# A change to a kernel

A Trainium2 kernel in raw Bass. Each change is traced through the code before it is run; then its result is given, and at the end why.

## The kernel

This version passes the check below. Lines that stand in the diff are not repeated here, as marked.

~~~python
from contextlib import ExitStack
import numpy as np
import concourse.bass as bass
from concourse import mybir
F32 = mybir.dt.float32
F32R = mybir.dt.float32r
I32 = mybir.dt.int32
ALU = mybir.AluOpType
ACT = mybir.ActivationFunctionType
AX_X = mybir.AxisListType.X
P = 128
D = 128
SEQ = 256
BLK = 512
TILES = BLK // P
SEQS = BLK // SEQ
EXPERTS = 8
CHUNKS = 32
TOPK = 2
GAMMA = 0.984375
EPS = 1e-5
LAG = 6
# ... lines 23 to 35 stand in the diff
    gap = chunk[None, :] - chunk[:, None]
    diag = np.where(gap > 0, GAMMA ** (2.0 * np.maximum(gap, 0)), 0.0)
    off = GAMMA ** (2.0 * (gap + P // 2))
    between = np.concatenate([diag, off, diag], axis=1)
    norm = [np.sqrt(sum(GAMMA ** k for k in range(i + 1))) for i in range(3)]
    within = np.zeros((P, P))
    for s in range(P):
        for c in range(2):
            t = 2 * (s // 2) + c
# ... lines 45 to 53 stand in the diff
        ctx.enter_context(nc.allow_non_contiguous_dma(reason="token ids and gate weights: 4-byte elements"))
        def sb(name, shape, dt=F32):
            return ctx.enter_context(nc.sbuf_tensor(name, shape, dt))
        def sem(name):
            return ctx.enter_context(nc.semaphore(name))
        w1_raw = sb("w1_raw", [P, CHUNKS, P])
        w1_hi = sb("w1_hi", [P, CHUNKS, P], F32R)
        w1_lo = sb("w1_lo", [P, CHUNKS, P], F32R)
        w2_sb = sb("w2_sb", [P, CHUNKS, D])
        wa = sb("wa", [P, 3 * D + EXPERTS])
# ... lines 64 to 90 stand in the diff
        att_abs = sb("att_abs", [P, TILES])
        att_den = sb("att_den", [P, TILES])
        att_rden = sb("att_rden", [P, TILES])
        h_mid = sb("h_mid", [P, 2, TILES, D])
        xT = sb("xT", [P, BLK])
        x_hi = sb("x_hi", [P, 2, BLK], F32R)
        x_lo = sb("x_lo", [P, 2, BLK], F32R)
        top = sb("top", [P, TILES, 8])
        top_rel = sb("top_rel", [P, TILES, TOPK])
        top_exp = sb("top_exp", [P, TILES, TOPK])
        top_sum = sb("top_sum", [P, TILES])
        top_rsum = sb("top_rsum", [P, TILES])
        gate = sb("gate", [P, TOPK, TILES])
        gate_all = sb("gate_all", [P, 2, TOPK, BLK])
        zs = sb("zs", [P, ZBUFS, TOPK, BLK])
        g = sb("g", [P, ZBUFS, TOPK, BLK])
        s = sb("s", [P, SBUFS, BLK])
        yT = sb("yT", [P, BLK])
        o = sb("o", [P, TILES, D])
        z = [ctx.enter_context(nc.psum_tensor(f"z{i}", [P, BLK], F32)) for i in range(ZBUFS)]
# ... lines 111 to 126 stand in the diff
        xT_psum, xT_ok, x_hi_ok, x_lo_ok = sem("xT_psum"), sem("xT_ok"), sem("x_hi_ok"), sem("x_lo_ok")
        logits, top_ok, top_rel_ok, top_exp_ok, top_sum_ok, top_rsum_ok, gate_ok = (
            sem(n) for n in ("logits", "top_ok", "top_rel_ok", "top_exp_ok", "top_sum_ok", "top_rsum_ok", "gate_ok"))
        gate_out, gate_in = sem("gate_out"), sem("gate_in")
        z_ok, zs_ok, g_ok, s_ok = sem("z_ok"), sem("zs_ok"), sem("g_ok"), sem("s_ok")
        mixed, yT_ok, y_psum, o_ok, stored = (sem(n) for n in ("mixed", "yT_ok", "y_psum", "o_ok", "stored"))
        def run_blocks(body_of):
            eng, body = body_of
            body(0, 0)
            body(1, 1)
            with eng.Fori(1, blocks // 2 - 1) as j:
                body(j * 2, 0)
                body(j * 2 + 1, 1)
            body(blocks - 2, 0, rows_left=False)
# ... lines 141 to 146 stand in the diff
            def spread_gate(a, par):
                sp.wait_ge(gate_ok, a + 1)
                sp.dma_start(gate_d[par].rearrange("k (t p) -> p k t", p=P), gate[:]).then_inc(gate_out, 16)
                sp.wait_ge(gate_out, a * 16 + 16)
                if not first(a, 2):
                    sp.wait_ge(zs_ok, a * CHUNKS - CHUNKS)
                sp.dma_start(gate_all[:, par], gate_d[par:par + 1].broadcast_to([P, TOPK, BLK])).then_inc(gate_in, 16)
# ... lines 154 to 173 stand in the diff
            def body(b, par, rows_left=True, front_left=True):
                if not first(b):
                    store(b - 1)
                if front_left:
                    spread_gate(b + 1, 1 - par)
            run_blocks((sp, body))
            store(blocks - 1)
            sp.wait_ge(stored, 16 * blocks)
        @block.gpsimd
        def _(pool):
            def take_ids(a):
                if not first(a, 2):
                    pool.wait_ge(rows_gathered, a * (16 * TILES))
                pool.tensor_copy(ids_now[:], ids[:, bass.ds(a * TILES, TILES)]).then_inc(ids_now_ok, 1)
            def await_ids(a):
                pool.wait_ge(ids_now_ok, a + 1)
# ... lines 190 to 203 stand in the diff
            def add(b, c):
                pool.wait_ge(g_ok, b * CHUNKS + (c + 1))
                if not (first(b) and c < SBUFS):
                    pool.wait_ge(mixed, b * CHUNKS + (c - SBUFS + 1))
                pool.tensor_tensor(s[:, c % SBUFS, :], g[:, c % ZBUFS, 0, :], g[:, c % ZBUFS, 1, :],
                                   ALU.add).then_inc(s_ok, 1)
# ... lines 210 to 229 stand in the diff
                    if rows_left and c == POOL_AT["gather"][0]:
                        await_ids(b + 2)
# ... lines 232 to 261 stand in the diff
                    act.wait_ge(y_psum, b)
                act.activation(yT[:], acc[par][:], ACT.Identity, bias=b2_twice[:, 0:1]).then_inc(yT_ok, 1)
            def gelus(b, c):
                act.wait_ge(zs_ok, b * CHUNKS + (c + 1))
                if not (first(b) and c < ZBUFS):
                    act.wait_ge(s_ok, b * CHUNKS + (c - ZBUFS + 1))
# ... lines 268 to 289 stand in the diff
                    gelus(b, c)
                    if c == ACT_AT["yT"] and not first(b):
# ... lines 292 to 334 stand in the diff
                                             ALU.mult, ALU.add, att_sum[:, n:n + 1]).then_inc(att_in_ok, 1)
                dve.tensor_tensor(att[:, r, :], bank[:, 0:SCORE_W], between[:], ALU.mult).then_inc(att_between, 1)
            def att_norm(a):
                dve.wait_ge(att_in_ok, a * TILES + TILES)
                dve.scalar_tensor_tensor(out=att_abs[:], in0=att_sum[:], scalar=-1.0, in1=att_sum[:],
                                         op0=ALU.mult, op1=ALU.max).then_inc(att_abs_ok, 1)
                dve.wait_ge(att_abs_ok, a + 1)
                dve.tensor_scalar(att_den[:], att_abs[:], 1.0, None, ALU.max).then_inc(att_den_ok, 1)
                dve.wait_ge(att_den_ok, a + 1)
                dve.reciprocal(att_rden[:], att_den[:]).then_inc(att_rden_ok, 1)
                dve.wait_ge(att_rden_ok, a + 1)
                for n in range(TILES):
                    here = att[:, n // 2, diagonal(n)]
                    dve.wait_ge(att_between, a * SEQS + (n // 2 + 1))
                    dve.scalar_tensor_tensor(out=here, in0=att_in[:, n, :], scalar=att_rden[:, n:n + 1], in1=here,
                                             op0=ALU.mult, op1=ALU.add).then_inc(att_ok, 1)
            def residual(a, par):
# ... lines 352 to 364 stand in the diff
            def gates(a):
                dve.wait_ge(top_exp_ok, a + 1)
                dve.tensor_tensor(top_sum[:], top_exp[:, :, 0], top_exp[:, :, 1], ALU.add).then_inc(top_sum_ok, 1)
                dve.wait_ge(top_sum_ok, a + 1)
                dve.reciprocal(top_rsum[:], top_sum[:]).then_inc(top_rsum_ok, 1)
                dve.wait_ge(top_rsum_ok, a + 1)
                if not first(a):
                    dve.wait_ge(gate_out, a * 16)
                dve.tensor_tensor(gate[:], top_exp[:].rearrange("p t k -> p k t"),
                                  top_rsum[:].rearrange("p (o t) -> p o t", o=1).broadcast_to([P, TOPK, TILES]),
                                  ALU.mult).then_inc(gate_ok, 1)
            def finish(b, par):
# ... lines 377 to 383 stand in the diff
                    dve.wait_ge(gate_in, b * 16 + 16)
                dve.wait_ge(z_ok, b * CHUNKS + (c + 1))
                if not (first(b) and c < ZBUFS):
# ... lines 387 to 437 stand in the diff
                        att_seq(a, 1)
                    if front_left and c == DVE_AT["att2"]:
# ... lines 440 to 463 stand in the diff
        def _(te):
            def passes(psum, w_hi, w_lo, m_hi, m_lo):
# ... lines 466 to 527 stand in the diff
                if not (first(b) and c < ZBUFS):
                    te.wait_ge(zs_ok, b * CHUNKS + (c - ZBUFS + 1))
                passes(z[c % ZBUFS][:], w1_hi[:, c, :], w1_lo[:, c, :], x_hi[:, par], x_lo[:, par]).then_inc(z_ok, 1)
            def mix(b, par, c):
                te.wait_ge(s_ok, b * CHUNKS + (c + 1))
                if c == 0 and not first(b, 2):
# ... lines 534 to 556 stand in the diff
                a, nxt = b + 1, 1 - par
                for c in range(CHUNKS):
                    if c == 0:
                        te.wait_ge(x_lo_ok, b + 1)
                    hidden(b, par, c)
                    if c >= LAG:
                        mix(b, par, c - LAG)
                    elif not first(b):
                        mix(b - 1, nxt, CHUNKS + c - LAG)
                    if c == PE_AT["yT"] and not first(b):
                        if front_left:
# ... lines 568 to 591 stand in the diff
            y_turn(blocks - 1, o_ok, blocks - 1)
_INS = ["x", "L0_tok_pe", "L0_attn_W", "L0_attn_b", "L0_ffn_Wg", "L0_ffn_W1", "L0_ffn_b1", "L0_ffn_W2", "L0_ffn_b2"]
def kernel(**inputs):
    import concourse.bacc as bacc
    from concourse.bass_utils import run_bass_kernel_spmd
    nc = bacc.Bacc("TRN2", target_bir_lowering=False, num_devices=1)
    arrays = {f"in_{n}": np.ascontiguousarray(inputs[n]) for n in _INS}
    between, within = attention_factors()
    arrays.update(const_between=between, const_within=within, const_ident=np.eye(P, dtype=np.float32))
# ... lines 601 to 607 stand in the diff
~~~

## The check

Each version is built for the chip and then run in the instruction-level simulator with its race detector on. The run must end, and the outputs must be finite and agree with the reference within bounds. A version can fail by a data race, a semaphore race, a deadlock, NaN or inf, wrong values, a read of memory that it has not written, or a refusal by the build. The simulator fills memory that was never written with NaN and refuses most reads of bytes that still belong to an earlier tile.

## Change 1, to the kernel above

~~~diff
--- before.py
+++ after.py
@@ -23,13 +23,16 @@
 ZBUFS = 4
 SBUFS = 8
 SCORE_W = 3 * P
-POOL_AT = {"gather": (2, 4, 6, 8), "ids": 1, "rstd2": 10, "exp": 18, "rstd1": 19}
-DVE_AT = {"v": 1, "att0": 3, "att1": 4, "att2": 5, "out": 8, "h_mid": 9, "stats2": 10, "moments2": 11, "norm2": 14,
-          "x_lo": 17, "stats1": 18, "moments1": 19, "top": 20, "gate": 22, "norm1": 23}
-ACT_AT = {"yT": 4, "x_hi": 15, "xaT": 24, "q": 27, "k": 28}
-PE_AT = {"v": 1, "scores0": 3, "scores1": 4, "yT": 8, "attended": 10, "xT": 17, "logits": 20, "xaT": 26, "q": 28,
-         "k": 29}
-ROW_B1, ROW_BQKV, ROW_B2 = 0, CHUNKS, CHUNKS + 3
+POOL_AT = {"ids": 1, "gather": (2, 4, 6, 8), "rstd": 12, "exp": 20}
+DVE_AT = {"att0": 5, "att1": 6, "att2": 7, "out": 9, "h_mid": 11, "stats": 12, "moments": 13, "norm": 16,
+          "x_lo": 19, "top": 21, "gate": 24}
+ACT_AT = {"q": 0, "k": 1, "yT": 5, "x_hi": 17}
+PE_AT = {"q": 1, "k": 2, "scores0": 5, "scores1": 6, "yT": 9, "attended": 11, "xT": 19, "logits": 22}
+COLS_H, COLS_Q, COLS_K, COLS_V = (slice(n * D, (n + 1) * D) for n in range(4))
+TAB_W = 4 * D
+TAB_HALVES = (slice(0, 5), slice(5, 10))
+TAB_STORE = 2
+ROW_B1, ROW_B2 = 0, CHUNKS
 ROWS = ROW_B2 + EXPERTS
 def attention_factors():
     chunk = np.arange(P) // 2
@@ -45,9 +48,13 @@
             if t >= s:
                 within[s, t] = GAMMA ** (t - s) / norm[1 + s % 2] / np.sqrt(float(D))
     return between.astype(np.float32), within.astype(np.float32)
-def build(nc, tok, pe, w_qkv, b_qkv, w_gate, w1, b1, w2, b2, between_d, within_d, ident_d, out, gate_d):
+def build(nc, tok, pe, w_qkv, b_qkv, w_gate, w1, b1, w2, b2, between_d, within_d, ident_d, out, table_d, gate_d):
     blocks = tok.shape[0] * tok.shape[1] // BLK
     tok_v = tok.rearrange("b (t p) -> p (b t)", p=P)
+    ids_all = pe.shape[0]
+    tab_tiles = -(-ids_all // P)
+    tab_p = ids_all // tab_tiles
+    assert tab_p * tab_tiles == ids_all
     out_v = out.rearrange("b (t p) d -> p (b t) d", p=P)
     ctx = ExitStack()
     with ctx:
@@ -64,27 +71,32 @@
         between = sb("between", [P, SCORE_W])
         within = sb("within", [P, P])
         ident = sb("ident", [P, P])
-        rows = sb("rows", [ROWS, P])
+        small = sb("small", [ROWS, P])
         cols = sb("cols", [P, ROWS])
         b2_sum = sb("b2_sum", [P, 1])
         b2_twice = sb("b2_twice", [P, 1])
-        bv = sb("bv", [P, D])
-        minus_half = sb("minus_half", [P, TILES])
+        b_all = sb("b_all", [P, 3 * D])
+        minus_half = sb("minus_half", [P, tab_tiles])
         warm = sb("warm", [P, TILES])
-        eps = sb("eps", [P, TILES])
+        eps = sb("eps", [P, tab_tiles])
         euler = sb("euler", [P, TILES, TOPK])
+        tab = sb("tab", [tab_p, tab_tiles, TAB_W])
+        tab_stats = sb("tab_stats", [tab_p, tab_tiles, 6])
+        tab_mean_var = sb("tab_mean_var", [tab_p, tab_tiles, 2])
+        tab_var_eps = sb("tab_var_eps", [tab_p, tab_tiles])
+        tab_rstd = sb("tab_rstd", [tab_p, tab_tiles])
+        tab_xn = sb("tab_xn", [tab_p, tab_tiles, D])
+        tab_xnT = sb("tab_xnT", [P, tab_tiles, tab_p])
         ids = sb("ids", [P, blocks * TILES], I32)
         ids_now = sb("ids_now", [P, TILES], I32)
-        h_tok = sb("h_tok", [P, 2, TILES, D])
+        rows = sb("rows", [P, 2, TILES, TAB_W])
         stats = sb("stats", [P, TILES, 6])
         mean_var = sb("mean_var", [P, TILES, 2])
         var_eps = sb("var_eps", [P, TILES])
         rstd = sb("rstd", [P, TILES])
         xn = sb("xn", [P, TILES, D])
-        xaT = sb("xaT", [P, BLK])
         qT = sb("qT", [P, BLK])
         kT = sb("kT", [P, BLK])
-        v_sb = sb("v_sb", [P, TILES, D])
         att_in = sb("att_in", [P, TILES, P])
         att = sb("att", [P, SEQS, SCORE_W])
         att_sum = sb("att_sum", [P, TILES])
@@ -111,16 +123,20 @@
         acc = [ctx.enter_context(nc.psum_tensor(f"acc{i}", [P, BLK], F32)) for i in range(2)]
         even = ctx.enter_context(nc.psum_tensor("even", [P, BLK], F32))
         odd = ctx.enter_context(nc.psum_tensor("odd", [P, BLK], F32))
-        wa_in, w1_in, w2_in, const_in, rows_in = (sem(n) for n in ("wa_in", "w1_in", "w2_in", "const_in", "rows_in"))
+        wa_in, w1_in, w2_in, ident_in, const_in, small_in = (
+            sem(n) for n in ("wa_in", "w1_in", "w2_in", "ident_in", "const_in", "small_in"))
+        tab_stats_ok, tab_moments, tab_var_eps_ok, tab_rstd_ok, tab_normed, tab_xT_psum, tab_xT_ok = (
+            sem(n) for n in ("tab_stats_ok", "tab_moments", "tab_var_eps_ok", "tab_rstd_ok", "tab_normed", "tab_xT_psum", "tab_xT_ok"))
+        pe_in = [sem("pe_in_0"), sem("pe_in_1")]
+        tab_psum, tab_ok, tab_stored = sem("tab_psum"), sem("tab_ok"), sem("tab_stored")
         w1_hi_ok, w1_lo_ok = sem("w1_hi_ok"), sem("w1_lo_ok")
         warmed = sem("warmed")
         cols_psum, cols_ok, b2_ok, b2_twice_ok, pool_consts = (
             sem(n) for n in ("cols_psum", "cols_ok", "b2_ok", "b2_twice_ok", "pool_consts"))
         first_ids_in, ids_in, ids_now_ok, rows_gathered = sem("first_ids_in"), sem("ids_in"), sem("ids_now_ok"), sem("rows_gathered")
-        ln = [{n: sem(f"ln{w}_{n}") for n in ("stats", "moments", "var_eps", "rstd", "normed")} for w in (1, 2)]
-        xaT_psum, xaT_ok = sem("xaT_psum"), sem("xaT_ok")
-        q_psum, q_ok, k_psum, k_ok, v_psum, v_ok = (
-            sem(n) for n in ("q_psum", "q_ok", "k_psum", "k_ok", "v_psum", "v_ok"))
+        stats_ok, moments_ok, var_eps_ok, rstd_ok, normed = (
+            sem(n) for n in ("stats_ok", "moments_ok", "var_eps_ok", "rstd_ok", "normed"))
+        q_psum, q_ok, k_psum, k_ok = (sem(n) for n in ("q_psum", "q_ok", "k_psum", "k_ok"))
         scores, att_in_ok, att_abs_ok, att_den_ok, att_rden_ok, att_between, att_ok = (
             sem(n) for n in ("scores", "att_in_ok", "att_abs_ok", "att_den_ok", "att_rden_ok", "att_between", "att_ok"))
         attended, h_mid_ok = sem("attended"), sem("h_mid_ok")
@@ -141,6 +157,8 @@
             body(blocks - 1, 1, rows_left=False, front_left=False)
         def first(b, n=1):
             return isinstance(b, int) and b < n
+        def tab_bank(j):
+            return (acc[0], acc[1], odd, z[3])[j % 4]
         block = ctx.enter_context(nc.Block())
         @block.sync
         def _(sp):
@@ -154,20 +172,24 @@
             def store(b):
                 sp.wait_ge(o_ok, b + 1)
                 sp.dma_start(out_v[:, bass.ds(b * TILES, TILES), :], o[:]).then_inc(stored, 16)
-            sp.dma_start(ids[:, 0:TILES], tok_v[:, 0:TILES]).then_inc(first_ids_in, 16)
-            sp.dma_start(ident[:], ident_d).then_inc(const_in, 16)
+            pe_v, table_v = (x.rearrange("(p j) n -> p j n", j=tab_tiles) for x in (pe, table_d))
+            for half in TAB_HALVES:
+                sp.dma_start(tab[:, half, COLS_H], pe_v[:, half, :]).then_inc(pe_in[half.start > 0], 16)
+            sp.dma_start(ident[:], ident_d).then_inc(ident_in, 16)
             sp.dma_start(wa[:, 0:3 * D], w_qkv).then_inc(wa_in, 16)
             sp.dma_start(wa[:, 3 * D:], w_gate).then_inc(wa_in, 16)
-            sp.dma_start(rows[ROW_BQKV:ROW_B2, :], b_qkv.rearrange("(r d) -> r d", d=P)).then_inc(rows_in, 16)
-            sp.dma_start(rows[ROW_B1:ROW_BQKV, :], b1.rearrange("e (c f) -> (e c) f", f=P)).then_inc(rows_in, 16)
-            sp.dma_start(rows[ROW_B2:ROWS, :], b2).then_inc(rows_in, 16)
-            sp.dma_start(bv[:], b_qkv[2 * D:3 * D].rearrange("(o d) -> o d", o=1).broadcast_to([P, D])
-                         ).then_inc(const_in, 16)
+            sp.dma_start(b_all[:], b_qkv.rearrange("(o d) -> o d", o=1).broadcast_to([P, 3 * D])).then_inc(const_in, 16)
+            sp.dma_start(small[ROW_B1:ROW_B2, :], b1.rearrange("e (c f) -> (e c) f", f=P)).then_inc(small_in, 16)
+            sp.dma_start(small[ROW_B2:ROWS, :], b2).then_inc(small_in, 16)
             sp.dma_start(between[:], between_d).then_inc(const_in, 16)
             sp.dma_start(within[:], within_d).then_inc(const_in, 16)
-            sp.wait_ge(rows_gathered, 16 * TILES)
+            sp.dma_start(ids[:, 0:TILES], tok_v[:, 0:TILES]).then_inc(first_ids_in, 16)
             sp.dma_start(w1_raw[:].rearrange("p (e c) f -> p e (c f)", e=EXPERTS),
                          w1.rearrange("e d f -> d e f")).then_inc(w1_in, 16)
+            for j in range(0, tab_tiles, TAB_STORE):
+                sp.wait_ge(tab_ok, j + TAB_STORE)
+                sp.dma_start(table_v[:, j:j + TAB_STORE, :], tab[:, j:j + TAB_STORE, :]).then_inc(tab_stored, 16)
+            sp.wait_ge(rows_gathered, 16 * TILES)
             sp.dma_start(ids[:, TILES:], tok_v[:, TILES:]).then_inc(ids_in, 16)
             sp.dma_start(w2_sb[:], w2.rearrange("e (c f) d -> f (e c) d", f=P)).then_inc(w2_in, 16)
             spread_gate(0, 0)
@@ -190,14 +212,14 @@
                 if not first(a, 2):
                     pool.wait_ge(h_mid_ok, a - 1)
             def gather(a, par, t):
-                pool.indirect_dma_start(out=h_tok[:, par, t, :], out_offset=None, in_=pe,
+                pool.indirect_dma_start(out=rows[:, par, t, :], out_offset=None, in_=table_d,
                                         in_offset=bass.IndirectOffsetOnAxis(ap=ids_now[:, t:t + 1], axis=0)
                                         ).then_inc(rows_gathered, 16)
-            def rstd_of(w, a):
-                pool.wait_ge(ln[w]["moments"], a * TILES + TILES)
-                pool.tensor_tensor(var_eps[:], mean_var[:, :, 1], eps[:], ALU.add).then_inc(ln[w]["var_eps"], 1)
-                pool.wait_ge(ln[w]["var_eps"], a + 1)
-                pool.tensor_tensor(rstd[:], var_eps[:], minus_half[:], ALU.pow).then_inc(ln[w]["rstd"], 1)
+            def rstd_of(a):
+                pool.wait_ge(moments_ok, a * TILES + TILES)
+                pool.tensor_tensor(var_eps[:], mean_var[:, :, 1], eps[:, 0:TILES], ALU.add).then_inc(var_eps_ok, 1)
+                pool.wait_ge(var_eps_ok, a + 1)
+                pool.tensor_tensor(rstd[:], var_eps[:], minus_half[:, 0:TILES], ALU.pow).then_inc(rstd_ok, 1)
             def exps(a):
                 pool.wait_ge(top_rel_ok, a + 1)
                 pool.tensor_tensor(top_exp[:], euler[:], top_rel[:], ALU.pow).then_inc(top_exp_ok, 1)
@@ -210,20 +232,26 @@
             pool.memset(minus_half[:], -0.5).then_inc(pool_consts, 1)
             pool.memset(eps[:], EPS).then_inc(pool_consts, 1)
             pool.memset(euler[:], float(np.e)).then_inc(pool_consts, 1)
+            for n, half in enumerate(TAB_HALVES):
+                pool.wait_ge(tab_moments, half.stop)
+                pool.tensor_tensor(tab_var_eps[:, half], tab_mean_var[:, half, 1], eps[0:tab_p, half], ALU.add
+                                   ).then_inc(tab_var_eps_ok, 1)
+                pool.wait_ge(tab_var_eps_ok, n + 1)
+                pool.tensor_tensor(tab_rstd[:, half], tab_var_eps[:, half], minus_half[0:tab_p, half], ALU.pow
+                                   ).then_inc(tab_rstd_ok, 1)
             pool.wait_ge(first_ids_in, 16)
             take_ids(0)
             await_ids(0)
+            pool.wait_ge(tab_stored, 16 * (tab_tiles // TAB_STORE))
             for t in range(TILES):
                 gather(0, 0, t)
-            rstd_of(0, 0)
             pool.wait_ge(ids_in, 16)
             pool.wait_ge(rows_gathered, 16 * TILES)
             take_ids(1)
             await_ids(1)
             for t in range(TILES):
                 gather(1, 1, t)
-            rstd_of(1, 0)
-            rstd_of(0, 1)
+            rstd_of(0)
             exps(0)
             def body(b, par, rows_left=True, front_left=True):
                 for c in range(CHUNKS):
@@ -232,30 +260,25 @@
                     add(b, c)
                     if rows_left and c == POOL_AT["ids"]:
                         take_ids(b + 2)
-                    if rows_left and c == POOL_AT["rstd1"]:
-                        rstd_of(0, b + 2)
                     if rows_left and c in POOL_AT["gather"]:
                         gather(b + 2, par, POOL_AT["gather"].index(c))
-                    if front_left and c == POOL_AT["rstd2"]:
-                        rstd_of(1, b + 1)
+                    if front_left and c == POOL_AT["rstd"]:
+                        rstd_of(b + 1)
                     if front_left and c == POOL_AT["exp"]:
                         exps(b + 1)
             run_blocks((pool, body))
         @block.scalar
         def _(act):
-            b1_col, b_col = cols[:, ROW_B1:ROW_BQKV], cols[:, ROW_BQKV:ROW_B2]
+            b1_col = cols[:, ROW_B1:ROW_B2]
             def round_off(dst, src, done):
                 act.activation(dst, src, ACT.Copy).then_inc(done, 1)
-            def xa_copy(a):
-                act.wait_ge(xaT_psum, a + 1)
-                act.activation(xaT[:], odd[:], ACT.Copy).then_inc(xaT_ok, 1)
-            def project(a, psum, psum_ok, dst, ok, bias):
-                act.wait_ge(psum_ok, a + 1)
-                act.activation(dst[:], psum[:], ACT.Identity, bias=bias).then_inc(ok, 1)
+            def copy(dst, bank, ready, count, done):
+                act.wait_ge(ready, count)
+                act.activation(dst, bank[:], ACT.Copy).then_inc(done, 1)
             def x_high(a, par):
                 act.wait_ge(xT_psum, a + 1)
-                round_off(x_hi[:, par, :], odd[:], x_hi_ok)
-                act.activation(xT[:], odd[:], ACT.Copy).then_inc(xT_ok, 1)
+                round_off(x_hi[:, par, :], even[:], x_hi_ok)
+                act.activation(xT[:], even[:], ACT.Copy).then_inc(xT_ok, 1)
             def y_bias(b, par):
                 act.wait_ge(mixed, b * CHUNKS + CHUNKS)
                 if not first(b):
@@ -268,22 +291,22 @@
                 act.activation(g[:, c % ZBUFS], zs[:, c % ZBUFS], ACT.Gelu,
                                bias=b1_col[:, c:c + 1]).then_inc(g_ok, 1)
             act.wait_ge(pool_consts, 3)
-            act.activation(warm[:], eps[:], ACT.Gelu).then_inc(warmed, 1)
+            act.activation(warm[:], eps[:, 0:TILES], ACT.Gelu).then_inc(warmed, 1)
             act.wait_ge(cols_psum, 1)
             act.activation(cols[:], even[:, 0:ROWS], ACT.Copy).then_inc(cols_ok, 1)
-            act.wait_ge(cols_ok, 1)
-            xa_copy(0)
+            for n, at in enumerate(range(0, tab_tiles, 4)):
+                tiles = min(4, tab_tiles - at)
+                act.wait_ge(tab_xT_psum, n + 1)
+                act.activation(tab_xnT[:, at:at + tiles, :],
+                               z[n][:, 0:tiles * tab_p].rearrange("p (j r) -> p j r", j=tiles), ACT.Copy
+                               ).then_inc(tab_xT_ok, 1)
             act.wait_ge(w1_in, 16)
             for e in range(EXPERTS):
                 part = slice(e * CHUNKS // EXPERTS, (e + 1) * CHUNKS // EXPERTS)
                 round_off(w1_hi[:, part], w1_raw[:, part], w1_hi_ok)
-                if e == 0:
-                    project(0, even, q_psum, qT, q_ok, b_col[:, 0:1])
-                    project(0, odd, k_psum, kT, k_ok, b_col[:, 1:2])
+            copy(qT[:], even, q_psum, 1, q_ok)
+            copy(kT[:], odd, k_psum, 1, k_ok)
             x_high(0, 0)
-            xa_copy(1)
-            project(1, even, q_psum, qT, q_ok, b_col[:, 0:1])
-            project(1, odd, k_psum, kT, k_ok, b_col[:, 1:2])
             act.wait_ge(b2_twice_ok, 1)
             def body(b, par, rows_left=True, front_left=True):
                 for c in range(CHUNKS):
@@ -292,43 +315,36 @@
                         y_bias(b - 1, 1 - par)
                     if front_left and c == ACT_AT["x_hi"]:
                         x_high(b + 1, 1 - par)
-                    if rows_left and c == ACT_AT["xaT"]:
-                        xa_copy(b + 2)
-                    if rows_left and c == ACT_AT["q"]:
-                        project(b + 2, even, q_psum, qT, q_ok, b_col[:, 0:1])
-                    if rows_left and c == ACT_AT["k"]:
-                        project(b + 2, odd, k_psum, kT, k_ok, b_col[:, 1:2])
+                    if front_left and c == ACT_AT["q"]:
+                        copy(qT[:], even, q_psum, b + 2, q_ok)
+                    if front_left and c == ACT_AT["k"]:
+                        copy(kT[:], odd, k_psum, b + 2, k_ok)
             run_blocks((act, body))
             y_bias(blocks - 1, 1)
         @block.vector
         def _(dve):
-            def statistics(w, a, src, ready, count):
-                dve.wait_ge(ready, count)
+            def statistics(a, par):
+                dve.wait_ge(h_mid_ok, a + 1)
                 for t in range(TILES):
-                    dve.bn_stats(stats[:, t, :], src[:, t, :]).then_inc(ln[w]["stats"], 1)
-            def await_statistics(w, a):
-                dve.wait_ge(ln[w]["stats"], a * TILES + TILES)
-            def moments(w, a):
+                    dve.bn_stats(stats[:, t, :], h_mid[:, par, t, :]).then_inc(stats_ok, 1)
+            def await_statistics(a):
+                dve.wait_ge(stats_ok, a * TILES + TILES)
+            def moments(a):
                 for t in range(TILES):
-                    dve.bn_aggr(mean_var[:, t, :], stats[:, t, :]).then_inc(ln[w]["moments"], 1)
-            def normalise(w, a, src):
-                dve.wait_ge(ln[w]["rstd"], a + 1)
+                    dve.bn_aggr(mean_var[:, t, :], stats[:, t, :]).then_inc(moments_ok, 1)
+            def normalise(a, par):
+                dve.wait_ge(rstd_ok, a + 1)
                 for t in range(TILES):
-                    dve.tensor_scalar(xn[:, t, :], src[:, t, :], mean_var[:, t, 0:1], rstd[:, t:t + 1],
-                                      ALU.subtract, ALU.mult).then_inc(ln[w]["normed"], 1)
+                    dve.tensor_scalar(xn[:, t, :], h_mid[:, par, t, :], mean_var[:, t, 0:1], rstd[:, t:t + 1],
+                                      ALU.subtract, ALU.mult).then_inc(normed, 1)
             def low(dst, psum, hi, hi_ok, count, done):
                 dve.wait_ge(hi_ok, count)
                 dve.tensor_tensor(dst, psum, hi.bitcast(F32), ALU.subtract).then_inc(done, 1)
-            def v_bias(a):
-                dve.wait_ge(v_psum, a + 1)
-                dve.tensor_tensor(v_sb[:], even[:].rearrange("p (t d) -> p t d", t=TILES),
-                                  bv[:].rearrange("p (o d) -> p o d", o=1).broadcast_to([P, TILES, D]), ALU.add
-                                  ).then_inc(v_ok, 1)
             def diagonal(n):
                 at = (n % 2) * 2 * P
                 return slice(at, at + P)
             def att_seq(a, r):
-                bank = (odd, even)[r]
+                bank = (even, odd)[r]
                 dve.wait_ge(scores, a * SEQS + (r + 1))
                 for n in (2 * r, 2 * r + 1):
                     dve.tensor_tensor_reduce(att_in[:, n, :], bank[:, diagonal(n)], within[:], 1.0, 0.0,
@@ -352,13 +368,13 @@
                 dve.wait_ge(attended, a + 1)
                 if not first(a, 2):
                     dve.wait_ge(o_ok, a - 1)
-                dve.tensor_tensor(h_mid[:, par], even[:].rearrange("p (t d) -> p t d", t=TILES), h_tok[:, par],
+                dve.tensor_tensor(h_mid[:, par], odd[:].rearrange("p (t d) -> p t d", t=TILES), rows[:, par, :, COLS_H],
                                   ALU.add).then_inc(h_mid_ok, 1)
             def await_logits(a):
                 dve.wait_ge(logits, a + 1)
             def top_two(a):
                 for t in range(TILES):
-                    dve.max(top[:, t, :], even[:, t * EXPERTS:(t + 1) * EXPERTS]).then_inc(top_ok, 1)
+                    dve.max(top[:, t, :], odd[:, t * EXPERTS:(t + 1) * EXPERTS]).then_inc(top_ok, 1)
                 dve.wait_ge(top_ok, a * TILES + TILES)
                 dve.tensor_tensor(top_rel[:], top[:, :, 0:TOPK], top[:, :, 0:1].broadcast_to([P, TILES, TOPK]),
                                   ALU.subtract).then_inc(top_rel_ok, 1)
@@ -377,7 +393,7 @@
                 dve.wait_ge(y_psum, b + 1)
                 if not first(b):
                     dve.wait_ge(stored, b * 16)
-                dve.tensor_tensor(o[:], odd[:].rearrange("p (t d) -> p t d", t=TILES), h_mid[:, par],
+                dve.tensor_tensor(o[:], even[:].rearrange("p (t d) -> p t d", t=TILES), h_mid[:, par],
                                   ALU.add).then_inc(o_ok, 1)
             def scale(b, par, c):
                 if c == 0:
@@ -387,51 +403,54 @@
                     dve.wait_ge(g_ok, b * CHUNKS + (c - ZBUFS + 1))
                 both = z[c % ZBUFS][:].rearrange("p (o n) -> p o n", o=1).broadcast_to([P, TOPK, BLK])
                 dve.tensor_tensor(zs[:, c % ZBUFS], both, gate_all[:, par], ALU.mult).then_inc(zs_ok, 1)
-            statistics(0, 0, h_tok[:, 0], rows_gathered, 16 * TILES)
-            await_statistics(0, 0)
-            moments(0, 0)
-            normalise(0, 0, h_tok[:, 0])
+            for n, half in enumerate(TAB_HALVES):
+                dve.wait_ge(pe_in[n], 16)
+                for j in range(half.start, half.stop):
+                    dve.bn_stats(tab_stats[:, j, :], tab[:, j, COLS_H]).then_inc(tab_stats_ok, 1)
+                dve.wait_ge(tab_stats_ok, half.stop)
+                for j in range(half.start, half.stop):
+                    dve.bn_aggr(tab_mean_var[:, j, :], tab_stats[:, j, :]).then_inc(tab_moments, 1)
+            for n, half in enumerate(TAB_HALVES):
+                dve.wait_ge(tab_rstd_ok, n + 1)
+                for j in range(half.start, half.stop):
+                    dve.tensor_scalar(tab_xn[:, j, :], tab[:, j, COLS_H], tab_mean_var[:, j, 0:1],
+                                      tab_rstd[:, j:j + 1], ALU.subtract, ALU.mult).then_inc(tab_normed, 1)
+            dve.wait_ge(const_in, 48)
+            for j in range(tab_tiles):
+                dve.wait_ge(tab_psum, j + 1)
+                dve.tensor_tensor(tab[:, j, D:], tab_bank(j)[0:tab_p, 0:3 * D], b_all[0:tab_p, :], ALU.add
+                                  ).then_inc(tab_ok, 1)
             dve.wait_ge(cols_ok, 1)
             dve.reduce_sum(b2_sum[:], cols[:, ROW_B2:ROWS], AX_X).then_inc(b2_ok, 1)
             dve.wait_ge(b2_ok, 1)
             dve.tensor_scalar(b2_twice[:], b2_sum[:], float(TOPK), None, ALU.mult).then_inc(b2_twice_ok, 1)
-            dve.wait_ge(const_in, 64)
             def w1_low(e):
                 part = slice(e * CHUNKS // EXPERTS, (e + 1) * CHUNKS // EXPERTS)
                 low(w1_lo[:, part], w1_raw[:, part], w1_hi[:, part], w1_hi_ok, e + 1, w1_lo_ok)
             for e in range(EXPERTS):
                 w1_low(e)
-            v_bias(0)
             att_seq(0, 0)
             att_seq(0, 1)
             att_norm(0)
             residual(0, 0)
-            statistics(1, 0, h_mid[:, 0], h_mid_ok, 1)
-            await_statistics(1, 0)
-            moments(1, 0)
-            normalise(1, 0, h_mid[:, 0])
-            statistics(0, 1, h_tok[:, 1], rows_gathered, 2 * 16 * TILES)
-            await_statistics(0, 1)
-            moments(0, 1)
-            low(x_lo[:, 0], odd[:], x_hi[:, 0], xT_ok, 1, x_lo_ok)
-            normalise(0, 1, h_tok[:, 1])
+            statistics(0, 0)
+            await_statistics(0)
+            moments(0)
+            normalise(0, 0)
+            low(x_lo[:, 0], even[:], x_hi[:, 0], xT_ok, 1, x_lo_ok)
             await_logits(0)
             top_two(0)
             gates(0)
             def body(b, par, rows_left=True, front_left=True):
                 a, nxt = b + 1, 1 - par
                 for c in range(CHUNKS):
-                    if front_left and c == DVE_AT["moments2"]:
-                        await_statistics(1, a)
-                    if rows_left and c == DVE_AT["moments1"]:
-                        await_statistics(0, b + 2)
+                    if front_left and c == DVE_AT["moments"]:
+                        await_statistics(a)
                     if front_left and c == DVE_AT["top"]:
                         await_logits(a)
                     scale(b, par, c)
                     if c == DVE_AT["out"] and not first(b):
                         finish(b - 1, nxt)
-                    if front_left and c == DVE_AT["v"]:
-                        v_bias(a)
                     if front_left and c == DVE_AT["att0"]:
                         att_seq(a, 0)
                     if front_left and c == DVE_AT["att1"]:
@@ -440,24 +459,18 @@
                         att_norm(a)
                     if front_left and c == DVE_AT["h_mid"]:
                         residual(a, nxt)
-                    if front_left and c == DVE_AT["stats2"]:
-                        statistics(1, a, h_mid[:, nxt], h_mid_ok, a + 1)
-                    if front_left and c == DVE_AT["moments2"]:
-                        moments(1, a)
-                    if front_left and c == DVE_AT["norm2"]:
-                        normalise(1, a, h_mid[:, nxt])
+                    if front_left and c == DVE_AT["stats"]:
+                        statistics(a, nxt)
+                    if front_left and c == DVE_AT["moments"]:
+                        moments(a)
+                    if front_left and c == DVE_AT["norm"]:
+                        normalise(a, nxt)
                     if front_left and c == DVE_AT["x_lo"]:
-                        low(x_lo[:, nxt], odd[:], x_hi[:, nxt], xT_ok, a + 1, x_lo_ok)
+                        low(x_lo[:, nxt], even[:], x_hi[:, nxt], xT_ok, a + 1, x_lo_ok)
                     if front_left and c == DVE_AT["top"]:
                         top_two(a)
                     if front_left and c == DVE_AT["gate"]:
                         gates(a)
-                    if rows_left and c == DVE_AT["stats1"]:
-                        statistics(0, b + 2, h_tok[:, par], rows_gathered, b * (16 * TILES) + 3 * 16 * TILES)
-                    if rows_left and c == DVE_AT["moments1"]:
-                        moments(0, b + 2)
-                    if rows_left and c == DVE_AT["norm1"]:
-                        normalise(0, b + 2, h_tok[:, par])
             run_blocks((dve, body))
             finish(blocks - 1, 1)
         @block.tensor
@@ -466,62 +479,51 @@
                 te.matmul(psum, w_hi, m_hi, start=True, stop=False)
                 te.matmul(psum, w_hi, m_lo, start=False, stop=False)
                 return te.matmul(psum, w_lo, m_hi, start=False, stop=True)
-            def turn(normed, bank, done):
-                te.wait_ge(*normed)
+            def turn(bank, tile_of, done):
                 for t in range(TILES):
-                    tr = te.transpose(bank[:, t * P:(t + 1) * P], xn[:, t, :], ident[:])
+                    tr = te.transpose(bank[:, t * P:(t + 1) * P], tile_of(t), ident[:])
                 tr.then_inc(done, 1)
-            def xa_turn(a):
+            def q_turn(a, par):
+                te.wait_ge(rows_gathered, a * (16 * TILES) + 16 * TILES)
                 if not first(a):
                     te.wait_ge(x_lo_ok, a)
-                turn((ln[0]["normed"], a * TILES + TILES), odd, xaT_psum)
-            def query(a):
-                te.wait_ge(xaT_ok, a + 1)
+                turn(even, lambda t: rows[:, par, t, COLS_Q], q_psum)
+            def k_turn(a, par):
                 if not first(a):
                     te.wait_ge(top_rel_ok, a)
-                te.matmul(even[:], wa[:, 0:D], xaT[:], start=True, stop=True).then_inc(q_psum, 1)
-            def key(a):
-                te.matmul(odd[:], wa[:, D:2 * D], xaT[:], start=True, stop=True).then_inc(k_psum, 1)
-            def value(a):
-                te.wait_ge(q_ok, a + 1)
-                for t in range(TILES):
-                    tok_t = slice(t * P, (t + 1) * P)
-                    mm = te.matmul(even[:, tok_t], xaT[:, tok_t], wa[:, 2 * D:3 * D], start=True, stop=True)
-                mm.then_inc(v_psum, 1)
+                turn(odd, lambda t: rows[:, par, t, COLS_K], k_psum)
             def score(a, r):
                 if r == 0:
-                    te.wait_ge(k_ok, a + 1)
-                else:
-                    te.wait_ge(v_ok, a + 1)
-                bank, at = (odd, even)[r], r * SEQ
+                    te.wait_ge(q_ok, a + 1)
+                te.wait_ge(k_ok, a + 1)
+                bank, at = (even, odd)[r], r * SEQ
                 te.matmul(bank[:, 0:2 * P], kT[:, at:at + P], qT[:, at:at + 2 * P], start=True, stop=True)
                 te.matmul(bank[:, 2 * P:3 * P], kT[:, at + P:at + 2 * P], qT[:, at + P:at + 2 * P],
                           start=True, stop=True).then_inc(scores, 1)
             def y_turn(b, bank_read, count):
                 te.wait_ge(bank_read, count)
                 te.wait_ge(yT_ok, b + 1)
-                for t in range(TILES):
-                    tr = te.transpose(odd[:, t * P:(t + 1) * P], yT[:, t * P:(t + 1) * P], ident[:])
-                tr.then_inc(y_psum, 1)
-            def attend(a):
+                turn(even, lambda t: yT[:, t * P:(t + 1) * P], y_psum)
+            def attend(a, par):
                 te.wait_ge(att_ok, a * TILES + TILES)
                 for r in range(SEQS):
                     at, t0 = r * SEQ, 2 * r
-                    te.matmul(even[:, at:at + P], att[:, r, 0:P], v_sb[:, t0, :], start=True, stop=True)
-                    te.matmul(even[:, at + P:at + 2 * P], att[:, r, P:2 * P], v_sb[:, t0, :], start=True, stop=False)
-                    mm = te.matmul(even[:, at + P:at + 2 * P], att[:, r, 2 * P:3 * P], v_sb[:, t0 + 1, :],
-                                   start=False, stop=True)
+                    v0, v1 = rows[:, par, t0, COLS_V], rows[:, par, t0 + 1, COLS_V]
+                    te.matmul(odd[:, at:at + P], att[:, r, 0:P], v0, start=True, stop=True)
+                    te.matmul(odd[:, at + P:at + 2 * P], att[:, r, P:2 * P], v0, start=True, stop=False)
+                    mm = te.matmul(odd[:, at + P:at + 2 * P], att[:, r, 2 * P:3 * P], v1, start=False, stop=True)
                 mm.then_inc(attended, 1)
             def x_turn(a):
                 if not first(a, 2):
                     te.wait_ge(o_ok, a - 1)
-                turn((ln[1]["normed"], a * TILES + TILES), odd, xT_psum)
+                te.wait_ge(normed, a * TILES + TILES)
+                turn(even, lambda t: xn[:, t, :], xT_psum)
             def logit(a):
                 te.wait_ge(xT_ok, a + 1)
                 te.wait_ge(h_mid_ok, a + 1)
                 for t in range(TILES):
                     tok_t = slice(t * P, (t + 1) * P)
-                    mm = te.matmul(even[:, t * EXPERTS:(t + 1) * EXPERTS], xT[:, tok_t], wa[:, 3 * D:],
+                    mm = te.matmul(odd[:, t * EXPERTS:(t + 1) * EXPERTS], xT[:, tok_t], wa[:, 3 * D:],
                                    start=True, stop=True)
                 mm.then_inc(logits, 1)
             def hidden(b, par, c):
@@ -534,23 +536,31 @@
                     te.wait_ge(yT_ok, b - 1)
                 te.matmul(acc[par][:], w2_sb[:, c, :], s[:, c % SBUFS, :], start=c == 0, stop=c == CHUNKS - 1
                           ).then_inc(mixed, 1)
-            te.wait_ge(const_in, 64)
-            te.wait_ge(rows_in, 48)
-            te.transpose(even[:, 0:ROWS], rows[:], ident[0:ROWS, 0:ROWS]).then_inc(cols_psum, 1)
-            xa_turn(0)
+            te.wait_ge(ident_in, 16)
+            te.wait_ge(small_in, 32)
+            te.transpose(even[:, 0:ROWS], small[:], ident[0:ROWS, 0:ROWS]).then_inc(cols_psum, 1)
+            for n, at in enumerate(range(0, tab_tiles, 4)):
+                for j in range(at, min(at + 4, tab_tiles)):
+                    te.wait_ge(tab_normed, j + 1)
+                    tr = te.transpose(z[n][:, (j - at) * tab_p:(j - at + 1) * tab_p], tab_xn[:, j, :],
+                                      ident[0:tab_p, 0:tab_p])
+                tr.then_inc(tab_xT_psum, 1)
             te.wait_ge(wa_in, 32)
+            for j in range(tab_tiles):
+                te.wait_ge(tab_xT_ok, j // 4 + 1)
+                if j >= 4:
+                    te.wait_ge(tab_ok, j - 3)
+                te.matmul(tab_bank(j)[0:tab_p, 0:3 * D], tab_xnT[:, j, :], wa[:, 0:3 * D], start=True, stop=True
+                          ).then_inc(tab_psum, 1)
             te.wait_ge(cols_ok, 1)
-            query(0)
-            key(0)
-            value(0)
+            q_turn(0, 0)
+            te.wait_ge(tab_ok, tab_tiles)
+            k_turn(0, 0)
             score(0, 0)
             score(0, 1)
-            attend(0)
+            attend(0, 0)
             x_turn(0)
             logit(0)
-            xa_turn(1)
-            query(1)
-            key(1)
             te.wait_ge(w1_lo_ok, EXPERTS)
             te.wait_ge(w2_in, 16)
             def body(b, par, rows_left=True, front_left=True):
@@ -568,24 +578,20 @@
                             y_turn(b - 1, att_between, a * SEQS + 1)
                         else:
                             y_turn(b - 1, x_lo_ok, b + 1)
-                    if front_left and c == PE_AT["v"]:
-                        value(a)
+                    if front_left and c == PE_AT["q"]:
+                        q_turn(a, nxt)
+                    if front_left and c == PE_AT["k"]:
+                        k_turn(a, nxt)
                     if front_left and c == PE_AT["scores0"]:
                         score(a, 0)
                     if front_left and c == PE_AT["scores1"]:
                         score(a, 1)
                     if front_left and c == PE_AT["attended"]:
-                        attend(a)
+                        attend(a, nxt)
                     if front_left and c == PE_AT["xT"]:
                         x_turn(a)
                     if front_left and c == PE_AT["logits"]:
                         logit(a)
-                    if rows_left and c == PE_AT["xaT"]:
-                        xa_turn(a + 1)
-                    if rows_left and c == PE_AT["q"]:
-                        query(a + 1)
-                    if rows_left and c == PE_AT["k"]:
-                        key(a + 1)
             run_blocks((te, body))
             for c in range(CHUNKS - LAG, CHUNKS):
                 mix(blocks - 1, 1, c)
@@ -601,7 +607,8 @@
     args = [nc.dram_tensor(n, a.shape, mybir.dt.from_np(a.dtype), kind="ExternalInput").ap() for n, a in arrays.items()]
     shape = (*inputs["x"].shape, D)
     out = nc.dram_tensor("out_h", shape, F32, kind="ExternalOutput").ap()
+    table_d = nc.dram_tensor("row_q_k_v_by_id", (inputs["L0_tok_pe"].shape[0], TAB_W), F32, kind="Internal").ap()
     gate_d = nc.dram_tensor("gate_by_token", (2, TOPK, BLK), F32, kind="Internal").ap()
-    build(nc, *args, out, gate_d)
+    build(nc, *args, out, table_d, gate_d)
     r = run_bass_kernel_spmd(nc, [arrays], core_ids=[0])
     return r.results[0]["out_h"]
~~~

### Trace

1. Hunks in order.
- Constants: new schedules; `COLS_H/Q/K/V`, `TAB_W` = 512, `TAB_HALVES` (0:5, 5:10), `TAB_STORE` = 2; `ROW_BQKV` dropped, so `ROWS` = 40.
- `build`: `table_d`, `tab_tiles`, `tab_p`.
- SBUF: `tab*`, `b_all`, `small`; `rows` becomes `[P, 2, TILES, TAB_W]`; `h_tok`, `xaT`, `v_sb`, `bv` go.
- Semaphores: `tab_*`, `pe_in[0..1]`, `ident_in`, `small_in`; first layer-norm set removed.
- SP: loads reordered, table stored to DRAM.
- Pool: rstd of the table, gathers from `table_d`.
- ACT: copies of q and k. DVE: table statistics, normalise, bias; `even` and `odd` swapped.
- TE: table transposes and matmuls, `q_turn`, `k_turn`; swapped banks.

2. Shapes. `TAB_HALVES` requires `tab_tiles` = 10; `pe.shape[0]` is not printed, so the assert and the 10 are taken as matching (1153 to 1280 ids, a multiple of 10). Row id = `p*10 + j` in both `pe_v` and `table_v`, so table rows keep their ids.

3. Space, bytes per partition, with `tab_p` = 128. Four W buffers are 65536; `wa` 1568 and the three constant tiles 2560 give 69664. `small`, `cols`, b2 pair 680: 70344. `b_all` 1536 and small constants 128: 72008. `tab` 20480, statistics 400, `tab_xn` and `tab_xnT` 10240: 103128. `ids_now` 16, `rows` 16384, layer-norm scalars 160: 119688. `xn`, `qT`, `kT` 6144: 125832. Attention 5184: 131016. `h_mid`, `xT`, `x_hi`, `x_lo` 14336: 145352. Top and gate tiles 256, `gate_all` 8192: 153800. `zs`, `g`, `s` 49152: 202952. `yT`, `o` 4096: 207048. `ids` adds 16 per block. The Trainium skill's SBUF page gives about 208 KiB, leaving about 5,800, room for roughly 360 blocks. The block count is unprinted; a batch of 512 sequences would be 256 blocks, 4096 bytes, which still fits. PSUM stays at 4 + 2 + 2 = 8 banks.

4. Table start. DVE waits `pe_in[n]` 16, writes `tab_stats`, waits `tab_stats_ok` 5 or 10, then aggregates. Pool waits `tab_moments` 5 or 10. DVE reads `tab_mean_var` after `tab_rstd_ok`, which lies behind that moments wait. TE transpose j waits `tab_normed` j+1.

5. Does Pool read `eps` before its memset has finished? Memsets of `minus_half`, `eps`, `euler` are followed directly by `pool.wait_ge(tab_moments, 5)` and the add; no wait on `pool_consts` comes between. Previously a completed later Pool copy (`ids_now_ok`) stood in between. The Trainium skill's GPSIMD page says core k serves partitions 16k..16k+15 of every instruction and starts the next after finishing its share; the hazard named is reading partitions a different core wrote. Here `eps[0:tab_p, half]` uses the same partitions as the memset, with the `euler` memset in between. So each core reads its own earlier write. `minus_half` is further behind `tab_var_eps_ok`. How strictly the detector treats a Pool read of this kind is not shown; some risk remains.

6. Table banks. Transposes use z[0], z[1], z[2] with 4, 4, 2 tiles, at most 512 columns. ACT copies after `tab_xT_psum` n+1. TE matmul j waits `tab_xT_ok` j//4+1; j=9 waits 3. Banks acc0, acc1, odd, z[3] recycle: j=4 waits `tab_ok` 1, j=9 waits 6, which is j=5's read of acc1. `te.wait_ge(tab_ok, 10)` precedes `k_turn(0, 0)` on odd and all hidden matmuls. `even` holds the 40 columns and `cols_ok` precedes `q_turn(0, 0)`.

7. Does the bias arrive? `b_all`, `between`, `within` count `const_in` to 48 and DVE waits 48. `small_in` gets 32 from two loads. `wa_in` is 32. TE's own wait is now `ident_in` 16. ACT lost `act.wait_ge(cols_ok, 1)`; its first use of `cols` is in `gelus`, after `b2_twice_ok`, which DVE increments only after waiting `cols_ok`.

8. Table store and gather. SP waits `tab_ok` 2, 4, .. 10, five stores, 80. `pool.wait_ge(tab_stored, 80)` is the full sum, so every row has landed before `gather(0, 0, t)`. SP blocks on `rows_gathered` 64 only after the stores. W1 is issued before them, so ACT's eight roundings do not wait on SP. No cycle.

9. `rows` reuse. `gather(b+2, par)` follows `h_mid_ok` b+1. `residual(b)` waits `attended` b+1, whose matmul follows `q_turn(b)`, `k_turn(b)` and all V reads on TE; the tensor page states that matmuls complete in program order. All readers of the old half are finished. For the middle a=5, `q_turn` waits `rows_gathered` 384, exactly the sixth set of four gathers, and `take_ids` waits all earlier gathers.

10. Bank `even`, body b, a=b+1. `q_turn(a)` waits `x_lo_ok` a, and `low` itself waited `xT_ok` after both ACT reads. `score(a,0)` waits `q_ok` a+1. `y_turn(b-1)` waits `att_between` 2a+1, after both reduces of that half on DVE. `x_turn(a)` waits `o_ok` a-1 = b, which is `finish(b-1)`. At b=0 no y turn exists and `normed` lies behind the attention reads. In the last body `y_turn` waits `x_lo_ok` b+1; the closing one waits `o_ok` blocks-1. Each previous reader is covered.

11. Bank `odd`. `k_turn(a)` waits `top_rel_ok` a, after the maxima of a-1. `score(a,1)` waits `k_ok`. `attend` waits `att_ok` 4a+4, behind `att_seq(a,1)`. `logit` waits `h_mid_ok` a+1, after `residual` reads odd. No two engines overlap in the bank.

12. Can the new slots lock? ACT at c=0 waits for TE's `q_turn` at c=1. TE there needs zs of the previous block, mix chunks 26 and 27 of b-1, and `x_lo_ok` from the previous body: no later ACT work. ACT at c=1 waits `k_turn` at c=2, where TE needs mix 28, whose gelus are done. `y_bias` at c=5 needs mix 31, issued by TE at c=5 after hidden 5.

13. Later slots. DVE at c=11 waits `attended`; TE at 11 needs zs 7 and s 5. Pool at c=12 waits moments, which DVE issues after scale 13, needing g 9. ACT at 17 waits `x_turn` at TE 19, needing zs 15 and s 13. DVE waits logits before scale 21; TE at 22 needs zs 18 and s 16. Pool at 20 waits `top_rel_ok`, and scale 21 needs g 17; gates at 24 need scale 24's g 20. All are already available, so every wait drains.

14. Values and operands. q and k transposed from biased table rows equal the old projections; V has tokens on partitions as `attend` needs. Pool touches no PSUM and each DVE add has at most one PSUM tensor. `xn` and `qT` are overwritten only after TE has passed their readers, through `attended` and `q_psum`.

15. Forecast: no certain fault found. The riskiest access is the Pool read of `eps` right after its memset, closed by the per-core ordering in step 5; next is `rows` reuse, closed by `pool.wait_ge(h_mid_ok, a - 1)`. A pass is expected, with the unseen id count and detector strictness as the residue.

Verdict before the run: it passes the check (chance of passing: 72 in 100).

### Result

The version failed with a data race.

~~~text
RaceCondition: Single-core race (core 0)
READ(eps) without proper synchronization with prior op WRITE(eps) which is Pool instruction #6, but this READ is only synchronized with Pool instructions through #4.
Prior Instruction I-166 :  PL Memset out=[dt.float32@eps_set:[[10, 128], [1, 10]]] mode=Const constant=925353388  update:S[pool_consts]++1
Current Instruction I-169 :  PL TensorTensor wait:S[tab_moments]>=5 out=[dt.float32@tab_var_eps_set:[[10, 125], [1, 5]]] in=[dt.float32@tab_mean_var_set+1:[[20, 125], [2, 5]], dt.float32@eps_set:[[10, 125], [1, 5]]] op=AluOpType.add  update:S[tab_var_eps_ok]++1
~~~

## Trying a fix

The message says that the Pool add (I-169) reads `eps`, written by the Pool memset I-166, instruction #6, while that read is synchronized only through Pool instruction #4. Its one wait, `tab_moments` at least 5, counts DVE work on `pe`, which never waits for the memsets. The three memsets increment `pool_consts`, but only ACT waits for 3. Change 1 set this off by placing the `tab_var_eps` add straight behind the memsets; step 5 saw the missing wait and wrongly took program order as enough. The `pow` reads of `minus_half` and the later `euler` read also lack a direct wait. A repair can make Pool wait for all three increments before its first read; one wait ahead of the loop covers both halves, both constants and every later use.

~~~diff
--- before.py
+++ after.py
@@ -233,4 +233,5 @@
             pool.memset(eps[:], EPS).then_inc(pool_consts, 1)
             pool.memset(euler[:], float(np.e)).then_inc(pool_consts, 1)
+            pool.wait_ge(pool_consts, 3)
             for n, half in enumerate(TAB_HALVES):
                 pool.wait_ge(tab_moments, half.stop)
~~~

The three memsets supply exactly 3 increments and precede the wait in program order, so it is satisfied without help from any engine and cannot lock. It orders the `eps`, `minus_half` and `euler` writes before every Pool read. No space or bank changes. The remaining risk is a second race that the early stop hid, in the table banks, the gather from `table_d` or the swapped `even` and `odd`; the printed waits appear to cover those. Chance of passing: 84 in 100.

The patched version passed the check.

The run confirms the cure: with Pool waiting for `pool_consts` 3, the check passes and no second fault shows; the patched version was not run on a chip. The table loop keeps its place and no part of the change is given up. The first add now also waits for the `euler` memset, which it does not read; the same line inside the loop, ahead of the add, would serve too.

## Why change 1 failed

The deciding rule is the checker's, given in its message: program order on Pool does not order a write before a later read. The Trainium skill's GPSIMD page agrees that completion does not hold back the next Pool instruction. Before the change, `rstd_of(0, 0)` came after `await_ids(0)`, whose wait on `ids_now_ok`, raised by a Pool copy issued after the memsets, protected the read.

Chip, not run: both operands start at the same partition, so the same core writes and reads each element. Whether a core's pushed write lands before its own next read is not settled here, so harm is unclear.

The trace in hindsight. Step 5 went wrong. It found the pair and saw that "no wait on `pool_consts` comes between", then closed with "So each core reads its own earlier write". That assumed that a core's earlier write is visible to its next instruction, and that the checker accepts this. The message contradicts the second, and the first does not follow from the per-core split: the GPSIMD page separates data pushed by the Q7 from data landed in SBUF, and ties completion to the semaphore. The `euler` memset in between is no wait either. The printed code showed the need: ACT, reading the same `eps`, has `act.wait_ge(pool_consts, 3)`, and Pool itself waits `tab_var_eps_ok` between its add and its pow. Step 15 repeated the unsupported closing.

Step 5's account of `minus_half` holds, since that wait follows a later Pool instruction. Step 3 took `tab_p` as 128; the message shows 125, so `tab_xnT` is 5000 bytes rather than 5120 and the total 206928. The space verdict does not change. The patched version passed, so the check found no second fault behind the first.

To carry over. When a change moves a Pool read of bytes that an earlier Pool instruction wrote, such as a memset constant, ahead of the semaphore wait that used to precede it, check that some wait still reaches that write's completion, directly or through other waits; a wait on another engine that never waited for the write does not count, nor does Pool program order.
